# A change to a kernel

A Trainium2 kernel in raw Bass. Each change is traced through the code before it is run; then its result is given, and at the end why.

## The inputs

From the reference program:

~~~python
kernel_name = 'mk_adj_preln_d1_adj_r2_6c73da'
_drawn_inputs = setup_inputs
def setup_inputs(seed: int=0):
    np.random.seed(seed)
    _w = jnp.asarray
    def _rec_inputs():
        import jax
        import jax.numpy as jnp
        _gk = jax.random.key(seed)
        x = -0.0005207 + 1.001 * jax.random.normal(jax.random.fold_in(_gk, 1), (16, 512, 128), jnp.float32)
        _a = jax.random.bernoulli(jax.random.fold_in(_gk, 2), 0.03125, (16, 512, 512))
        _a = jnp.logical_or(_a, jnp.swapaxes(_a, -1, -2))
        _a = jnp.logical_or(_a, jnp.eye(512, dtype=bool))
        _af = _a.astype(jnp.float32)
        _af = _af * jax.random.uniform(jax.random.fold_in(_gk, 3), (16, 512, 512), jnp.float32, 0.05, 1)
        adj = _af
        return (x, adj)
    x, adj = _rec_inputs()
    def _L0_gnn_setup():
        import jax, jax.numpy as jnp
        import numpy as np
        B, N, F = (8, 512, 128)
        OUT, REL = (128, 16)
        NADJ = 7
        key = jax.random.key(seed)
        k0, k1, k2, k3, k4 = jax.random.split(key, 5)
        features = jax.random.normal(k0, (B, N, F), dtype=jnp.float32)
        A1 = jax.random.uniform(k1, (B, N, N), dtype=jnp.float32)
        A2 = jax.random.uniform(k2, (B, N, N), dtype=jnp.float32)
        W = jax.random.normal(k3, (NADJ, F + REL, OUT), dtype=jnp.float32) * 0.05
        W_edges = jnp.ones((NADJ, REL), dtype=jnp.float32)
        b = jax.random.uniform(k4, (N, OUT), dtype=jnp.float32, minval=-0.05, maxval=0.05)
        return {'features': features, 'A1': A1, 'A2': A2, 'W': W, 'W_edges': W_edges, 'b': b}
    _L0_gnn_all = _L0_gnn_setup()
    _L0_gnn_in = {k: v for k, v in _L0_gnn_all.items() if k in ('W', 'W_edges', 'b')}
    del _L0_gnn_all
    return {'x': x, 'adj': adj, 'L0_gnn_W': _L0_gnn_in['W'], 'L0_gnn_W_edges': _L0_gnn_in['W_edges'], 'L0_gnn_b': _L0_gnn_in['b']}
def setup_inputs(seed=0):
    import zlib
    import numpy as np
    out = dict(_drawn_inputs(seed))
    spreads = {'L0_gnn_W_edges': (1.0, 0.2)}
    factors = {'L0_gnn_b': 8.0}
    for name, (base, spread) in spreads.items():
        noise = np.random.default_rng([zlib.crc32(name.encode()), seed]).standard_normal(out[name].shape)
        drawn = base * np.exp(spread * noise) if base else spread * noise
        out[name] = jnp.asarray(drawn.astype(out[name].dtype))
    for name, factor in factors.items():
        out[name] = (out[name] * factor).astype(out[name].dtype)
    return out
~~~

## The kernel

This version passes the check below. Parts that the changes do not touch are left out, as marked.

~~~python
from contextlib import ExitStack
import concourse.bass as bass
from concourse import mybir
def gnn_layer(nc, x, adj, W, W_edges, bias, out):
    fp32 = mybir.dt.float32
    fp32r = mybir.dt.float32r
    ALU = mybir.AluOpType
    ACT = mybir.ActivationFunctionType
    B, N, F = x.shape
    R, FE, O = W.shape
    REL = FE - F
    P = 128
    C = N // P
    EPS = 1e-5
    W_DVE = R // 2
    WARM = 8
    FWD, BWD, EYE = (0, 1), (3, 4), (2, 5, 6)
    ORDER = (*EYE, *FWD, *BWD)
    BANK = {EYE[0]: 0, EYE[1]: 1, FWD[0]: 2, FWD[1]: 0, BWD[0]: 2, BWD[1]: 0, EYE[2]: 1}
    SUMS_BANK = 1
    S = 2 * C
    PAIRS = B // 2
    HALF = N // 2
    ctx = ExitStack()
    with ctx:
        def sb(name, shape, dt=fp32):
            return ctx.enter_context(nc.sbuf_tensor(name, shape, dt))
        def bank(name):
            return ctx.enter_context(nc.psum_tensor(name, [P, N], fp32))
        def sem(name):
            return ctx.enter_context(nc.semaphore(name))
        def pair(make, name, *args):
            return [make(f"{name}{q}", *args) for q in range(2)]
        ident = sb("ident", [P, P])
# ... lines 35 to 37 left out
        w_lo = sb("w_lo", [P, R, O], fp32r)
        we_sb = sb("we_sb", [R * REL, O])
        wedge = sb("wedge", [R * REL, 1])
        own_relation = sb("own_relation", [R * REL, R])
        wedge_cols = sb("wedge_cols", [R * REL, R])
        c_col = sb("c_col", [P, R])
        bias_sb = sb("bias_sb", [P, C, O])
        warm = sb("warm", [P, N], fp32r)
        a_sb = pair(sb, "a_sb", [P, C, N])
        a_hi = pair(sb, "a_hi", [P, C, N], fp32r)
        a_lo = pair(sb, "a_lo", [P, C, N], fp32r)
        at_hi = pair(sb, "at_hi", [P, C, N], fp32r)
        at_lo = pair(sb, "at_lo", [P, C, N], fp32r)
        x_sb = pair(sb, "x_sb", [P, C, F])
        xb_sb = pair(sb, "xb_sb", [P, C, F])
        h_sb = pair(sb, "h_sb", [P, C, F])
        h_hi = pair(sb, "h_hi", [P, C, F], fp32r)
        h_lo = pair(sb, "h_lo", [P, C, F], fp32r)
        ht_hi = pair(sb, "ht_hi", [P, N], fp32r)
        ht_lo = pair(sb, "ht_lo", [P, N], fp32r)
        stats = pair(sb, "stats", [P, C, 6])
# ... lines 59 to 65 left out
        sum_all = pair(sb, "sum_all", [P, 2, N])
        fwd_hi = sb("fwd_hi", [P, N], fp32r)
        fwd_lo = sb("fwd_lo", [P, N], fp32r)
        bwd_hi = sb("bwd_hi", [P, N], fp32r)
        bwd_lo = sb("bwd_lo", [P, N], fp32r)
        best = pair(sb, "best", [P, N])
        o_sb = pair(sb, "o_sb", [P, C, O])
        at_ps = pair(bank, "at_ps")
        turn_ps = bank("turn_ps")
        fwd_ps = bank("fwd_ps")
        bwd_ps = bank("bwd_ps")
        rel_ps = [bank(f"rel_ps{i}") for i in range(3)]
        sums_dram = [nc.dram_tensor(f"sums_dram{q}", [S, P], fp32, kind="Internal").ap() for q in range(2)]
        def at_bank(b, i):
            return rel_ps[i] if isinstance(b, int) and b == 0 and i < 2 else at_ps[i % 2]
        w_loaded, we_loaded, wedge_loaded, bias_loaded = (
            sem(s) for s in ("w_loaded", "we_loaded", "wedge_loaded", "bias_loaded"))
        a_loaded = [[sem(f"a_loaded{q}_{j}") for j in range(C)] for q in range(2)]
        x_loaded = pair(sem, "x_loaded")
        out_stored = pair(sem, "out_stored")
        sums_stored, sums_spread = pair(sem, "sums_stored"), pair(sem, "sums_spread")
        ident_zeroed, ident_ready, consts_ready = sem("ident_zeroed"), sem("ident_ready"), sem("consts_ready")
        warm_zeroed = sem("warm_zeroed")
        own_relation_ready, wedge_cols_ready = sem("own_relation_ready"), sem("wedge_cols_ready")
        h0_ready, h0_hi_ready, h0_lo_ready = sem("h0_ready"), sem("h0_hi_ready"), sem("h0_lo_ready")
# ... lines 91 to 94 left out
        h_ready, h_hi_ready, h_lo_ready = sem("h_ready"), sem("h_hi_ready"), sem("h_lo_ready")
        h_turned, ht_hi_ready, ht_lo_ready = sem("h_turned"), sem("ht_hi_ready"), sem("ht_lo_ready")
# ... lines 97 to 100 left out
        at_lo_ready = [sem(f"at_lo_ready{i}") for i in range(C)]
        sums_turned, sum_rows_ready = sem("sums_turned"), sem("sum_rows_ready")
        xb_ready = sem("xb_ready")
# ... lines 104 to 107 left out
        joined = [sem(f"joined{r}") for r in range(R)]
        best_turned, out_ready = sem("best_turned"), sem("out_ready")
        half_filled, half_done, half_joined, half_turned, half_out_ready = (
            sem(s) for s in ("half_filled", "half_done", "half_joined", "half_turned", "half_out_ready"))
        def wait(eng, semaphore, count):
            if not isinstance(count, int) or count > 0:
                eng.wait_ge(semaphore, count)
        def after(k, q):
            return (k, 1) if q == 0 else (k + 1, 0)
        def before(k, q):
            return (k, 0) if q == 1 else (k - 1, 1)
        def is_batch(b, n):
            return isinstance(b, int) and b == n
        def rel_bank(b, r):
            return rel_ps[2] if isinstance(b, int) and b == 0 and r == EYE[1] else rel_ps[BANK[r]]
        def later_batches(eng, step):
            step(0, 1, 2)
            with eng.Fori(1, PAIRS - 1) as k:
                step(k, 0, 2)
                step(k, 1, 2)
            step(PAIRS - 1, 0, 1)
            step(PAIRS - 1, 1, 0)
        block = ctx.enter_context(nc.Block())
        @block.sync
        def _(sp):
            def load_x(k, q):
                sp.dma_start(x_sb[q][:], x[2 * k + q, :, :].rearrange("(j p) f -> p j f", p=P)).then_inc(x_loaded[q], 16)
            def load_a(k, q, j):
                sp.dma_start(a_sb[q][:, j, :], adj[2 * k + q, j * P:(j + 1) * P, :]).then_inc(a_loaded[q][j], 16)
            def reload_x(k, q):
                b = 2 * k + q
                sp.wait_ge(h_ready, b + 1)
                sp.wait_ge(xb_ready, b + 1)
                load_x(k + 1, q)
            def reload_a(k, q):
                b = 2 * k + q
                sp.wait_ge(a_turned[C - 1], b + 1)
                for j in range(C):
                    sp.wait_ge(a_lo_ready[j], b + 1)
                    load_a(k + 1, q, j)
            def spread_sums(k, q):
                b = 2 * k + q
                sp.wait_ge(sum_rows_ready, b + 1)
                sp.dma_start(sums_dram[q][:, :], sum_rows[q][:]).then_inc(sums_stored[q], 16)
                sp.wait_ge(sums_stored[q], 16 * (k + 1))
                sp.dma_start(sum_all[q][:].rearrange("p t n -> p (t n)"),
                             sums_dram[q].rearrange("s p -> (s p)").unsqueeze(0).to_broadcast([P, 2 * N])
                             ).then_inc(sums_spread[q], 16)
            def store(k, q):
                sp.wait_ge(out_ready, 2 * k + q + 1)
                sp.dma_start(out[2 * k + q, :, :].rearrange("(j p) o -> p j o", p=P), o_sb[q][:]).then_inc(out_stored[q], 16)
            def step(k, q, more, stored=True):
                if stored:
                    store(k - 1, q)
                if more:
                    reload_x(k, q)
                    reload_a(k, q)
                spread_sums(k, q)
            load_x(0, 0)
            for j in range(C):
                load_a(0, 0, j)
            sp.wait_ge(a_loaded[0][0], 16)
            load_x(0, 1)
            sp.dma_start(w_sb[:], W[:, 0:F, :].rearrange("r f o -> f r o")).then_inc(w_loaded, 16)
            for j in range(C):
                load_a(0, 1, j)
            sp.dma_start(we_sb[:], W[:, F:FE, :]).then_inc(we_loaded, 16)
            with nc.allow_non_contiguous_dma(reason="a few hundred bytes, once"):
                sp.dma_start(wedge[:], W_edges.rearrange("r (d one) -> (r d) one", one=1)).then_inc(wedge_loaded, 16)
            sp.dma_start(bias_sb[:], bias.rearrange("(j p) o -> p j o", p=P)).then_inc(bias_loaded, 16)
            step(0, 0, True, stored=False)
            step(0, 1, True, stored=False)
            with sp.Fori(1, PAIRS - 1) as k:
                step(k, 0, True)
                step(k, 1, True)
            step(PAIRS - 1, 0, False)
            step(PAIRS - 1, 1, False)
            store(PAIRS - 1, 0)
            for half, (ready, count) in enumerate(((half_out_ready, 1), (out_ready, B))):
                sp.wait_ge(ready, count)
                sp.dma_start(out[B - 1, half * HALF:(half + 1) * HALF, :].rearrange("(j p) o -> p j o", p=P),
                             o_sb[1][:, half * C // 2:(half + 1) * C // 2, :]).then_inc(out_stored[1], 16)
            sp.wait_ge(out_stored[0], 16 * PAIRS)
            sp.wait_ge(out_stored[1], 16 * (PAIRS + 1))
        @block.gpsimd
        def _(pool):
            def reciprocal_std(k, q):
                b = 2 * k + q
                pool.wait_ge(mean_var_ready, b + 1)
                wait(pool, h_ready, b - 1)
                pool.tensor_tensor(var_eps[q][:], mean_var[q][:, :, 1], eps[:], ALU.add)
                pool.tensor_tensor(neg_mean[q][:], mean_var[q][:, :, 0], minus_one[:], ALU.mult).then_inc(ve_ready, 1)
                pool.wait_ge(ve_ready, b + 1)
                pool.tensor_tensor(rstd[q][:], var_eps[q][:], minus_half[:], ALU.pow).then_inc(rstd_ready, 1)
                pool.wait_ge(rstd_ready, b + 1)
                pool.tensor_tensor(shift[q][:], neg_mean[q][:], rstd[q][:], ALU.mult).then_inc(shift_ready, 1)
            def split_a(k, q, j):
                b = 2 * k + q
                pool.wait_ge(a_hi_ready[j], b + 1)
                wait(pool, bwd_done, b - 1)
                pool.tensor_tensor(a_lo[q][:, j, :], a_sb[q][:, j, :], a_hi[q][:, j, :].bitcast(fp32),
                                   ALU.subtract).then_inc(a_lo_ready[j], 1)
            def split_h(k, q):
                b = 2 * k + q
                pool.wait_ge(h_hi_ready, b + 1)
                wait(pool, fwd_done, b - 1)
                wait(pool, bwd_done, b - 1)
                pool.tensor_tensor(h_lo[q][:], h_sb[q][:], h_hi[q][:].bitcast(fp32),
                                   ALU.subtract).then_inc(h_lo_ready, 1)
            def add_bias(k, q):
                b = 2 * k + q
                pool.wait_ge(x_loaded[q], 16 * (k + 1))
                wait(pool, out_ready, b - 1)
                pool.tensor_tensor(xb_sb[q][:], x_sb[q][:], bias_sb[:], ALU.add).then_inc(xb_ready, 1)
            def first_step():
                ahead = (0, 1)
                split_a(0, 0, 2)
                split_a(0, 0, 3)
                reciprocal_std(*ahead)
                pool.wait_ge(w_hi_ready, 1)
                pool.tensor_tensor(w_lo[:, W_DVE:, :], w_sb[:, W_DVE:, :], w_hi[:, W_DVE:, :].bitcast(fp32),
                                   ALU.subtract).then_inc(w_lo_ready, 1)
                pool.wait_ge(bias_loaded, 16)
                add_bias(0, 0)
            def step(k, q, left):
                if is_batch(2 * k + q, 1):
                    split_a(k, q, 0)
                    reciprocal_std(*after(k, q))
                    split_a(k, q, 1)
                    split_a(k, q, 2)
                    split_a(k, q, 3)
                    add_bias(k, q)
                else:
                    if left:
                        reciprocal_std(*after(k, q))
                    add_bias(k, q)
                    split_a(k, q, 2)
                    split_a(k, q, 3)
                if left:
                    ahead = after(k, q)
                    split_h(*ahead)
                    split_a(*ahead, 0)
                    split_a(*ahead, 1)
            pool.memset(ident[:], 0.0).then_inc(ident_zeroed, 1)
            pool.memset(minus_half[:], -0.5)
            pool.memset(eps[:], EPS)
# ... lines 254 to 256 left out
                               pattern=[[-1, P]], channel_multiplier=1).then_inc(ident_ready, 1)
            pool.wait_ge(consts_ready, 1)
            pool.wait_ge(ve_ready, 1)
            pool.tensor_tensor(rstd[0][:], var_eps[0][:], minus_half[:], ALU.pow).then_inc(rstd_ready, 1)
            first_step()
            later_batches(pool, step)
        @block.scalar
        def _(act):
            def round_a(k, q, j):
                b = 2 * k + q
                act.wait_ge(a_loaded[q][j], 16 * (k + 1))
                wait(act, bwd_done, b - 1)
                wait(act, sums_turned, b - 1)
                act.activation(a_hi[q][:, j, :], a_sb[q][:, j, :], ACT.Copy,
                               accum_out=sums[q][:, 0, j:j + 1]).then_inc(a_hi_ready[j], 1)
            def round_at(k, q, i):
                b = 2 * k + q
                act.wait_ge(a_turned[i], b + 1)
                wait(act, fwd_done, b - 1)
                wait(act, sums_turned, b - 1)
                act.activation(at_hi[q][:, i, :], at_bank(b, i)[:], ACT.Copy,
                               accum_out=sums[q][:, 1, i:i + 1]).then_inc(at_hi_ready[i], 1)
            def normalise(k, q):
                b = 2 * k + q
                act.wait_ge(x_loaded[q], 16 * (k + 1))
                act.wait_ge(shift_ready, b + 1)
                wait(act, h_lo_ready, b - 1)
                wait(act, h_turned, b - 1)
                for j in range(C):
                    last = act.activation(h_sb[q][:, j, :], x_sb[q][:, j, :], ACT.Relu,
                                          bias=shift[q][:, j:j + 1], scale=rstd[q][:, j:j + 1])
                last.then_inc(h_ready, 1)
            def round_ht(k, q):
                b = 2 * k + q
                act.wait_ge(h_turned, b + 1)
                wait(act, rel_done[EYE[-1]], b - 1)
                act.activation(ht_hi[q][:], turn_ps[:], ACT.Copy).then_inc(ht_hi_ready, 1)
            def round_fwd(k, q):
                b = 2 * k + q
                act.wait_ge(fwd_done, b + 1)
                wait(act, rel_done[FWD[-1]], b)
                act.activation(fwd_hi[:], fwd_ps[:], ACT.Copy).then_inc(fwd_hi_ready, 1)
            def round_bwd(k, q):
                b = 2 * k + q
                act.wait_ge(bwd_done, b + 1)
                wait(act, rel_done[BWD[-1]], b)
                act.activation(bwd_hi[:], bwd_ps[:], ACT.Copy).then_inc(bwd_hi_ready, 1)
            def take_sums(k, q, turned_ps=rel_ps[SUMS_BANK]):
# ... lines 305 to 318 left out
            def first_step():
                ahead = (0, 1)
                act.wait_ge(w_loaded, 16)
                act.activation(w_hi[:], w_sb[:], ACT.Copy).then_inc(w_hi_ready, 1)
                take_sums(0, 0)
                round_at(*ahead, 0)
                round_at(*ahead, 1)
                normalise(*ahead)
                act.wait_ge(c_ready, 1)
                join_first(0, 0)
                round_fwd(0, 0)
                round_ht(*ahead)
                round_at(*ahead, 2)
                round_at(*ahead, 3)
                round_a(*ahead, 0)
                round_a(*ahead, 1)
            def step(k, q, left):
                b = 2 * k + q
                prev = before(k, q)
                second = is_batch(b, 1)
                if not second:
                    round_at(k, q, 2)
                    round_at(k, q, 3)
                if not left:
                    take_sums(k, q, at_ps[0])
                join_first(k, q)
                if second:
                    act.wait_ge(joined[EYE[1]], b)
                else:
                    act.wait_ge(joined[BWD[0]], b - 1)
                fill(*prev, FWD[0], rel_ps[BANK[FWD[0]]], filled[FWD[0]])
                if second:
                    round_a(k, q, 2)
                act.wait_ge(joined[EYE[0]], b + 1)
                fill(*prev, FWD[1], rel_ps[BANK[FWD[1]]], filled[FWD[1]])
                if second:
                    round_a(k, q, 3)
                    round_bwd(*prev)
                if left:
                    ahead = after(k, q)
                    normalise(*ahead)
                act.wait_ge(joined[FWD[0]], b)
                fill(*prev, BWD[0], rel_ps[BANK[BWD[0]]], filled[BWD[0]])
                if left:
                    round_at(*ahead, 0)
                    take_sums(k, q)
                act.wait_ge(joined[FWD[1]], b)
                fill(*prev, BWD[1], rel_ps[BANK[BWD[1]]], filled[BWD[1]])
                if left:
                    round_at(*ahead, 1)
                    round_ht(*ahead)
                    round_fwd(k, q)
                    for j in range(C):
                        round_a(*ahead, j)
                    round_bwd(k, q)
                else:
                    round_fwd(k, q)
            act.wait_ge(consts_ready, 1)
            act.activation(neg_mean[1][:], minus_one[:], ACT.Copy)
            def normalise_chunk(j):
                act.activation(h_sb[0][:, j, :], x_sb[0][:, j, :], ACT.Relu, bias=shift[0][:, j:j + 1],
                               scale=rstd[0][:, j:j + 1]).then_inc(h_ready if j == C - 1 else h0_ready, 1)
# ... lines 381 to 406 left out
        def _(dve):
            def moments(k, q):
                dve.wait_ge(x_loaded[q], 16 * (k + 1))
                for j in range(C):
                    last = dve.bn_stats(stats[q][:, j, :], x_sb[q][:, j, :])
                last.then_inc(bn_done, 1)
            def mean_and_variance(q):
                for j in range(C):
                    last = dve.bn_aggr(mean_var[q][:, j, :], stats[q][:, j, :])
                last.then_inc(mean_var_ready, 1)
            def round_h(k, q):
                b = 2 * k + q
                dve.wait_ge(h_ready, b + 1)
                wait(dve, fwd_done, b - 1)
                wait(dve, bwd_done, b - 1)
                dve.tensor_copy(h_hi[q][:], h_sb[q][:]).then_inc(h_hi_ready, 1)
            def split_at(k, q, i):
                b = 2 * k + q
                dve.wait_ge(at_hi_ready[i], b + 1)
                wait(dve, fwd_done, b - 1)
                dve.tensor_tensor(at_lo[q][:, i, :], at_bank(b, i)[:], at_hi[q][:, i, :].bitcast(fp32),
                                  ALU.subtract).then_inc(at_lo_ready[i], 1)
            def split_ht(k, q):
                b = 2 * k + q
                dve.wait_ge(ht_hi_ready, b + 1)
                wait(dve, rel_done[EYE[-1]], b - 1)
                dve.tensor_tensor(ht_lo[q][:], turn_ps[:], ht_hi[q][:].bitcast(fp32),
                                  ALU.subtract).then_inc(ht_lo_ready, 1)
            def split_fwd(k, q):
                dve.wait_ge(fwd_hi_ready, 2 * k + q + 1)
                dve.tensor_tensor(fwd_lo[:], fwd_ps[:], fwd_hi[:].bitcast(fp32),
                                  ALU.subtract).then_inc(fwd_lo_ready, 1)
            def split_bwd(k, q):
                dve.wait_ge(bwd_hi_ready, 2 * k + q + 1)
                dve.tensor_tensor(bwd_lo[:], bwd_ps[:], bwd_hi[:].bitcast(fp32),
                                  ALU.subtract).then_inc(bwd_lo_ready, 1)
            def join(k, q, r, held=None):
                b = 2 * k + q
                held = rel_bank(b, r) if held is None else held
                dve.wait_ge(rel_done[r], b + 1)
                dve.wait_ge(joined[ORDER[ORDER.index(r) - 1]], b + 1)
                if r in EYE:
                    dve.scalar_tensor_tensor(out=best[q][:], in0=held[:], scalar=c_col[:, r:r + 1],
                                             in1=best[q][:], op0=ALU.add, op1=ALU.max).then_inc(joined[r], 1)
                else:
                    dve.tensor_tensor(best[q][:], held[:], best[q][:], ALU.max).then_inc(joined[r], 1)
            def finish(k, q):
                b = 2 * k + q
                dve.wait_ge(best_turned, b + 1)
                dve.wait_ge(xb_ready, b + 1)
                wait(dve, out_stored[q], 16 * k)
                dve.tensor_tensor(o_sb[q][:].rearrange("p j o -> p (j o)"), turn_ps[:],
                                  xb_sb[q][:].rearrange("p j o -> p (j o)"), ALU.add).then_inc(out_ready, 1)
            def first_step():
                ahead = (0, 1)
                dve.wait_ge(w_hi_ready, 1)
                dve.tensor_tensor(w_lo[:, :W_DVE, :], w_sb[:, :W_DVE, :], w_hi[:, :W_DVE, :].bitcast(fp32),
                                  ALU.subtract).then_inc(w_lo_ready, 1)
                dve.wait_ge(own_relation_ready, 1)
                dve.wait_ge(wedge_loaded, 16)
                dve.tensor_tensor(wedge_cols[:], wedge[:].to_broadcast([R * REL, R]), own_relation[:],
                                  ALU.mult).then_inc(wedge_cols_ready, 1)
                split_at(*ahead, 0)
                split_at(*ahead, 1)
                dve.wait_ge(c_multiplied, 1)
                dve.tensor_copy(c_col[:], rel_ps[0][:, 0:R]).then_inc(c_ready, 1)
                round_h(*ahead)
                dve.wait_ge(h_hi_ready, 2)
                dve.tensor_tensor(h_lo[1][:], h_sb[1][:], h_hi[1][:].bitcast(fp32),
                                  ALU.subtract).then_inc(h_lo_ready, 1)
                split_fwd(0, 0)
                split_ht(*ahead)
                split_at(*ahead, 2)
                join(0, 0, EYE[1])
                join(0, 0, EYE[2])
                moments(1, 0)
                dve.wait_ge(bn_done, 3)
                mean_and_variance(0)
                split_at(*ahead, 3)
            def step(k, q, left):
                b = 2 * k + q
                prev = before(k, q)
                if not is_batch(b, 1):
                    finish(k - 1, q)
                    split_at(k, q, 2)
                    split_at(k, q, 3)
                split_bwd(*prev)
                join(k, q, EYE[1])
                join(*prev, FWD[0])
                if left:
                    ahead = after(k, q)
                    round_h(*ahead)
                join(*prev, FWD[1])
                if left:
                    split_at(*ahead, 0)
                if left > 1:
                    moments(k + 1, q)
                join(*prev, BWD[0])
                if left > 1:
                    dve.wait_ge(bn_done, b + 3)
                if left:
                    split_at(*ahead, 1)
                if left > 1:
                    mean_and_variance(q)
                join(*prev, BWD[1])
                if left:
                    split_ht(*ahead)
                join(k, q, EYE[2])
                split_fwd(k, q)
            dve.memset(warm[:].bitcast(fp32), 0.0).then_inc(warm_zeroed, 1)
            dve.wait_ge(ident_ready, 1)
            dve.tensor_reduce(own_relation[:], ident[0:R * REL, 0:R * REL].rearrange("p (r d) -> p r d", d=REL),
                              mybir.AxisListType.X, ALU.add).then_inc(own_relation_ready, 1)
            moments(0, 0)
            dve.wait_ge(bn_done, 1)
            mean_and_variance(0)
            dve.wait_ge(mean_var_ready, 1)
            dve.wait_ge(consts_ready, 1)
            dve.tensor_tensor(var_eps[0][:], mean_var[0][:, :, 1], eps[:], ALU.add).then_inc(ve_ready, 1)
            def split_a(j):
                dve.wait_ge(a_hi_ready[j], 1)
                dve.tensor_tensor(a_lo[0][:, j, :], a_sb[0][:, j, :], a_hi[0][:, j, :].bitcast(fp32),
                                  ALU.subtract).then_inc(a_lo_ready[j], 1)
            def round_h_chunk(j):
                last = j == C - 1
                dve.wait_ge(h_ready if last else h0_ready, 1 if last else j + 1)
                dve.tensor_copy(h_hi[0][:, j, :], h_sb[0][:, j, :]).then_inc(h_hi_ready if last else h0_hi_ready, 1)
            def split_h_chunk(j):
                last = j == C - 1
                dve.wait_ge(h_hi_ready if last else h0_hi_ready, 1 if last else j + 1)
                dve.tensor_tensor(h_lo[0][:, j, :], h_sb[0][:, j, :], h_hi[0][:, j, :].bitcast(fp32),
                                  ALU.subtract).then_inc(h_lo_ready if last else h0_lo_ready, 1)
            split_a(0)
            dve.wait_ge(rstd_ready, 1)
# ... lines 541 to 551 left out
            split_ht(0, 0)
            first_step()
            later_batches(dve, step)
            k, q = PAIRS - 1, 1
            split_bwd(k, q)
            join(k, q, FWD[0])
            finish(k, 0)
            join(k, q, FWD[1])
            join(k, q, BWD[0], fwd_ps)
            dve.wait_ge(joined[BWD[0]], B)
            for half, (held, done, count, after_it) in enumerate(((rel_ps[BANK[EYE[2]]], half_done, 1, half_joined),
                                                                  (bwd_ps, rel_done[BWD[1]], B, joined[BWD[1]]))):
                cols = slice(half * HALF, (half + 1) * HALF)
                dve.wait_ge(done, count)
                dve.tensor_tensor(best[q][:, cols], held[:, cols], best[q][:, cols], ALU.max).then_inc(after_it, 1)
            dve.wait_ge(xb_ready, B)
            dve.wait_ge(out_stored[1], 16 * (PAIRS - 1))
            for half, (turned, count, after_it) in enumerate(((half_turned, 1, half_out_ready),
                                                              (best_turned, B, out_ready))):
                cols = slice(half * HALF, (half + 1) * HALF)
                dve.wait_ge(turned, count)
                dve.tensor_tensor(o_sb[1][:].rearrange("p j o -> p (j o)")[:, cols], at_ps[half][:, cols],
                                  xb_sb[1][:].rearrange("p j o -> p (j o)")[:, cols], ALU.add).then_inc(after_it, 1)
        @block.tensor
        def _(pe):
            def turn_a(k, q, i):
                b = 2 * k + q
                if i == 0:
                    for j in range(C):
                        pe.wait_ge(a_loaded[q][j], 16 * (k + 1))
                if i >= 2:
                    pe.wait_ge(at_lo_ready[i - 2], b + 1)
                else:
                    pe.wait_ge(at_lo_ready[i + 2], b)
                for j in range(C):
                    last = pe.transpose(at_bank(b, i)[:, j * P:(j + 1) * P], a_sb[q][:, j, i * P:(i + 1) * P], ident[:])
                last.then_inc(a_turned[i], 1)
            def turn_h(k, q):
                b = 2 * k + q
                pe.wait_ge(h_ready, b + 1)
                if isinstance(b, int) and b == 1:
                    pe.wait_ge(ht_lo_ready, 1)
                else:
                    wait(pe, out_ready, b - 2)
                    wait(pe, ht_lo_ready, b)
                for j in range(C):
                    last = pe.transpose(turn_ps[:, j * P:(j + 1) * P], h_sb[q][:, j, :], ident[:])
                last.then_inc(h_turned, 1)
            def turn_sums(k, q, to=rel_ps[SUMS_BANK]):
                b = 2 * k + q
                pe.wait_ge(a_hi_ready[C - 1], b + 1)
                pe.wait_ge(at_hi_ready[C - 1], b + 1)
                if is_batch(b, 0):
                    pe.wait_ge(at_lo_ready[1], 1)
                pe.transpose(to[0:S, 0:P], sums[q][:].rearrange("p t c -> p (t c)"), ident[:]).then_inc(sums_turned, 1)
            def turn_best(k, q, ht_count):
                b = 2 * k + q
                pe.wait_ge(joined[ORDER[-1]], b + 1)
                pe.wait_ge(ht_lo_ready, ht_count)
                for j in range(C):
                    last = pe.transpose(turn_ps[:, j * P:(j + 1) * P], best[q][:, j * P:(j + 1) * P], ident[:])
                last.then_inc(best_turned, 1)
            def passes(out, w_hi_, w_lo_, m_hi, m_lo, start, stop, onto=False):
                pe.matmul(out, w_hi_, m_hi, start=start, stop=False, skip_group_check=onto)
                pe.matmul(out, w_hi_, m_lo, start=False, stop=False, skip_group_check=onto)
                return pe.matmul(out, w_lo_, m_hi, start=False, stop=stop, skip_group_check=onto)
            def bwd(k, q, j):
                b = 2 * k + q
# ... lines 620 to 625 left out
                if j == 0:
                    wait(pe, bwd_lo_ready, b)
                pe.wait_ge(a_hi_ready[j], b + 1)
                pe.wait_ge(a_lo_ready[j], b + 1)
                last = passes(bwd_ps[:], h_hi[q][:, j, :], h_lo[q][:, j, :], a_hi[q][:, j, :], a_lo[q][:, j, :],
                              j == 0, j == C - 1)
                if j == C - 1:
                    last.then_inc(bwd_done, 1)
            def fwd(k, q, i):
                b = 2 * k + q
                if i == 0:
                    pe.wait_ge(h_hi_ready, b + 1)
                    pe.wait_ge(h_lo_ready, b + 1)
                    wait(pe, fwd_lo_ready, b)
                pe.wait_ge(at_hi_ready[i], b + 1)
                pe.wait_ge(at_lo_ready[i], b + 1)
                last = passes(fwd_ps[:], h_hi[q][:, i, :], h_lo[q][:, i, :], at_hi[q][:, i, :], at_lo[q][:, i, :],
                              i == 0, i == C - 1)
                if i == C - 1:
                    last.then_inc(fwd_done, 1)
            def eye(k, q, r):
                b = 2 * k + q
                if r == EYE[0]:
                    pe.wait_ge(ht_hi_ready, b + 1)
                    pe.wait_ge(ht_lo_ready, b + 1)
                    if is_batch(b, 1):
                        pe.wait_ge(joined[EYE[0]], 1)
                    else:
                        wait(pe, joined[BWD[1]], b - 1)
                elif r == EYE[1]:
                    wait(pe, joined[EYE[2]], b)
# ... lines 657 to 662 left out
            def along(k, q, r, to=None):
                b = 2 * k + q
                to = rel_ps[BANK[r]] if to is None else to
                pe.wait_ge(filled[r], b + 1)
                if r in FWD:
                    hi, lo = fwd_hi, fwd_lo
                    pe.wait_ge(fwd_hi_ready, b + 1)
                    pe.wait_ge(fwd_lo_ready, b + 1)
                else:
                    hi, lo = bwd_hi, bwd_lo
                    pe.wait_ge(bwd_hi_ready, b + 1)
                    pe.wait_ge(bwd_lo_ready, b + 1)
                passes(to[:], w_hi[:, r, :], w_lo[:, r, :], hi[:], lo[:], False, True, onto=True).then_inc(rel_done[r], 1)
            def first_step():
                ahead = (0, 1)
                bwd(0, 0, 0)
                bwd(0, 0, 1)
                turn_h(0, 0)
                bwd(0, 0, 2)
                fwd(0, 0, 0)
                bwd(0, 0, 3)
                turn_sums(0, 0)
                turn_a(*ahead, 0)
                fwd(0, 0, 1)
                fwd(0, 0, 2)
                turn_a(*ahead, 1)
                fwd(0, 0, 3)
                pe.wait_ge(we_loaded, 16)
                pe.wait_ge(wedge_cols_ready, 1)
                pe.matmul(rel_ps[0][:, 0:R], we_sb[:], wedge_cols[:], start=True, stop=True).then_inc(c_multiplied, 1)
                pe.wait_ge(w_hi_ready, 1)
                pe.wait_ge(w_lo_ready, 2)
                pe.wait_ge(c_ready, 1)
                eye(0, 0, EYE[0])
                eye(0, 0, EYE[1])
                turn_h(*ahead)
                eye(0, 0, EYE[2])
                turn_a(*ahead, 2)
                turn_a(*ahead, 3)
            def step(k, q, left):
                b = 2 * k + q
                ahead, prev = after(k, q), before(k, q)
                fwd(k, q, 0)
                eye(k, q, EYE[0])
                fwd(k, q, 1)
                if not left:
                    pe.wait_ge(at_lo_ready[2], B)
                    turn_sums(k, q, at_ps[0])
                eye(k, q, EYE[1])
                fwd(k, q, 2)
                along(*prev, FWD[0])
                fwd(k, q, 3)
                along(*prev, FWD[1])
                if left:
                    turn_a(*ahead, 0)
                    turn_a(*ahead, 1)
                    turn_h(*ahead)
                    pe.wait_ge(joined[EYE[1]], b + 1)
                    turn_sums(k, q)
                bwd(k, q, 0)
                along(*prev, BWD[0])
                bwd(k, q, 1)
                along(*prev, BWD[1])
                bwd(k, q, 2)
                eye(k, q, EYE[2])
                bwd(k, q, 3)
                if left:
                    turn_a(*ahead, 2)
                    turn_a(*ahead, 3)
                    turn_best(*prev, b + 2)
            pe.wait_ge(warm_zeroed, 1)
            for _ in range(WARM):
                pe.matmul(rel_ps[2][:], warm[:, 0:P], warm[:], start=True, stop=True)
            pe.wait_ge(ident_ready, 1)
            for j in range(C):
                pe.wait_ge(a_loaded[0][j], 16)
                for i in range(C):
                    last = pe.transpose(at_bank(0, i)[:, j * P:(j + 1) * P], a_sb[0][:, j, i * P:(i + 1) * P], ident[:])
                    if j == C - 1:
                        last.then_inc(a_turned[i], 1)
            first_step()
            later_batches(pe, step)
            k, q = PAIRS - 1, 1
            along(k, q, FWD[0])
            turn_best(k, 0, B)
            along(k, q, FWD[1])
            along(k, q, BWD[0], fwd_ps)
            r = BWD[1]
            for half, (to, ready, count, done) in enumerate(((rel_ps[BANK[EYE[2]]], half_filled, 1, half_done),
                                                             (bwd_ps, filled[r], B, rel_done[r]))):
                cols = slice(half * HALF, (half + 1) * HALF)
                pe.wait_ge(ready, count)
                passes(to[:, cols], w_hi[:, r, :], w_lo[:, r, :], bwd_hi[:, cols], bwd_lo[:, cols],
                       False, True, onto=True).then_inc(done, 1)
            pe.wait_ge(at_lo_ready[3], B)
            pe.wait_ge(sum_rows_ready, B)
            for half, (ready, count, after_it) in enumerate(((half_joined, 1, half_turned),
                                                             (joined[r], B, best_turned))):
                pe.wait_ge(ready, count)
                for j in range(half * C // 2, (half + 1) * C // 2):
                    last = pe.transpose(at_ps[half][:, j * P:(j + 1) * P], best[q][:, j * P:(j + 1) * P], ident[:])
                last.then_inc(after_it, 1)
_INS = ["x", "adj", "L0_gnn_W", "L0_gnn_W_edges", "L0_gnn_b"]
def kernel(**inputs):
    import numpy as np
    import concourse.bacc as bacc
    from concourse import mybir
    from concourse.bass_utils import run_bass_kernel_spmd
    nc = bacc.Bacc("TRN2", target_bir_lowering=False, num_devices=1)
    arrays, args = {}, []
    for name in _INS:
        a = np.ascontiguousarray(inputs[name])
        arrays[f"in_{name}"] = a
        args.append(nc.dram_tensor(f"in_{name}", a.shape, mybir.dt.from_np(a.dtype), kind="ExternalInput").ap())
    out = nc.dram_tensor("out", inputs["x"].shape, mybir.dt.float32, kind="ExternalOutput").ap()
    gnn_layer(nc, *args, out)
    r = run_bass_kernel_spmd(nc, [arrays], core_ids=[0])
    return r.results[0]["out"]
~~~

## The check

Each version is built for the chip and then run in the instruction-level simulator with its race detector on. The run must end, and the outputs must be finite and agree with the reference within bounds. A version can fail by a data race, a semaphore race, a deadlock, NaN or inf, wrong values, a read of memory that it has not written, or a refusal by the build. The simulator fills memory that was never written with NaN and refuses most reads of bytes that still belong to an earlier tile.

## Change 1, to the kernel above

~~~diff
--- before.py
+++ after.py
@@ -19,6 +19,8 @@
     BANK = {EYE[0]: 0, EYE[1]: 1, FWD[0]: 2, FWD[1]: 0, BWD[0]: 2, BWD[1]: 0, EYE[2]: 1}
     SUMS_BANK = 1
     S = 2 * C
+    Q = 32
+    G = P // Q
     PAIRS = B // 2
     HALF = N // 2
     ctx = ExitStack()
@@ -41,7 +43,7 @@
         own_relation = sb("own_relation", [R * REL, R])
         wedge_cols = sb("wedge_cols", [R * REL, R])
         c_col = sb("c_col", [P, R])
-        bias_sb = sb("bias_sb", [P, C, O])
+        bias_sb = sb("bias_sb", [P, N])
         warm = sb("warm", [P, N], fp32r)
         a_sb = pair(sb, "a_sb", [P, C, N])
         a_hi = pair(sb, "a_hi", [P, C, N], fp32r)
@@ -49,7 +51,8 @@
         at_hi = pair(sb, "at_hi", [P, C, N], fp32r)
         at_lo = pair(sb, "at_lo", [P, C, N], fp32r)
         x_sb = pair(sb, "x_sb", [P, C, F])
-        xb_sb = pair(sb, "xb_sb", [P, C, F])
+        xp_sb = pair(sb, "xp_sb", [P, N])
+        xb_sb = pair(sb, "xb_sb", [P, N])
         h_sb = pair(sb, "h_sb", [P, C, F])
         h_hi = pair(sb, "h_hi", [P, C, F], fp32r)
         h_lo = pair(sb, "h_lo", [P, C, F], fp32r)
@@ -69,7 +72,8 @@
         bwd_hi = sb("bwd_hi", [P, N], fp32r)
         bwd_lo = sb("bwd_lo", [P, N], fp32r)
         best = pair(sb, "best", [P, N])
-        o_sb = pair(sb, "o_sb", [P, C, O])
+        turned = pair(sb, "turned", [P, N])
+        o_sb = pair(sb, "o_sb", [P, N])
         at_ps = pair(bank, "at_ps")
         turn_ps = bank("turn_ps")
         fwd_ps = bank("fwd_ps")
@@ -81,7 +85,7 @@
         w_loaded, we_loaded, wedge_loaded, bias_loaded = (
             sem(s) for s in ("w_loaded", "we_loaded", "wedge_loaded", "bias_loaded"))
         a_loaded = [[sem(f"a_loaded{q}_{j}") for j in range(C)] for q in range(2)]
-        x_loaded = pair(sem, "x_loaded")
+        x_loaded, xp_loaded = pair(sem, "x_loaded"), pair(sem, "xp_loaded")
         out_stored = pair(sem, "out_stored")
         sums_stored, sums_spread = pair(sem, "sums_stored"), pair(sem, "sums_spread")
         ident_zeroed, ident_ready, consts_ready = sem("ident_zeroed"), sem("ident_ready"), sem("consts_ready")
@@ -132,13 +136,24 @@
         def _(sp):
             def load_x(k, q):
                 sp.dma_start(x_sb[q][:], x[2 * k + q, :, :].rearrange("(j p) f -> p j f", p=P)).then_inc(x_loaded[q], 16)
+            def by_blocks(nodes):
+                return nodes.rearrange("(c n) (g f) -> g n c f", n=Q, f=Q)
+            def load_by_blocks(to, nodes, loaded):
+                for g in range(G):
+                    sp.dma_start(to[g * Q:(g + 1) * Q, :].rearrange("n (c f) -> n c f", f=Q),
+                                 by_blocks(nodes)[g]).then_inc(loaded, 16)
+            def store_by_blocks(nodes, held, cols, stored):
+                for g in range(G):
+                    sp.dma_start(by_blocks(nodes)[g],
+                                 held[g * Q:(g + 1) * Q, cols].rearrange("n (c f) -> n c f", f=Q)).then_inc(stored, 16)
             def load_a(k, q, j):
                 sp.dma_start(a_sb[q][:, j, :], adj[2 * k + q, j * P:(j + 1) * P, :]).then_inc(a_loaded[q][j], 16)
             def reload_x(k, q):
-                b = 2 * k + q
-                sp.wait_ge(h_ready, b + 1)
-                sp.wait_ge(xb_ready, b + 1)
+                sp.wait_ge(h_ready, 2 * k + q + 1)
                 load_x(k + 1, q)
+            def reload_xp(k, q):
+                sp.wait_ge(xb_ready, 2 * k + q + 1)
+                load_by_blocks(xp_sb[q], x[2 * k + 2 + q, :, :], xp_loaded[q])
             def reload_a(k, q):
                 b = 2 * k + q
                 sp.wait_ge(a_turned[C - 1], b + 1)
@@ -155,14 +170,18 @@
                              ).then_inc(sums_spread[q], 16)
             def store(k, q):
                 sp.wait_ge(out_ready, 2 * k + q + 1)
-                sp.dma_start(out[2 * k + q, :, :].rearrange("(j p) o -> p j o", p=P), o_sb[q][:]).then_inc(out_stored[q], 16)
+                store_by_blocks(out[2 * k + q, :, :], o_sb[q], slice(0, N), out_stored[q])
             def step(k, q, more, stored=True):
-                if stored:
-                    store(k - 1, q)
+                if isinstance(k, int) and k == 0 and q == 0:
+                    spread_sums(k, q)
                 if more:
                     reload_x(k, q)
                     reload_a(k, q)
-                spread_sums(k, q)
+                    reload_xp(k, q)
+                if stored:
+                    store(k - 1, q)
+                if not (isinstance(k, int) and k == 0 and q == 0):
+                    spread_sums(k, q)
             load_x(0, 0)
             for j in range(C):
                 load_a(0, 0, j)
@@ -174,7 +193,9 @@
             sp.dma_start(we_sb[:], W[:, F:FE, :]).then_inc(we_loaded, 16)
             with nc.allow_non_contiguous_dma(reason="a few hundred bytes, once"):
                 sp.dma_start(wedge[:], W_edges.rearrange("r (d one) -> (r d) one", one=1)).then_inc(wedge_loaded, 16)
-            sp.dma_start(bias_sb[:], bias.rearrange("(j p) o -> p j o", p=P)).then_inc(bias_loaded, 16)
+            load_by_blocks(bias_sb, bias, bias_loaded)
+            for q in range(2):
+                load_by_blocks(xp_sb[q], x[q, :, :], xp_loaded[q])
             step(0, 0, True, stored=False)
             step(0, 1, True, stored=False)
             with sp.Fori(1, PAIRS - 1) as k:
@@ -185,10 +206,10 @@
             store(PAIRS - 1, 0)
             for half, (ready, count) in enumerate(((half_out_ready, 1), (out_ready, B))):
                 sp.wait_ge(ready, count)
-                sp.dma_start(out[B - 1, half * HALF:(half + 1) * HALF, :].rearrange("(j p) o -> p j o", p=P),
-                             o_sb[1][:, half * C // 2:(half + 1) * C // 2, :]).then_inc(out_stored[1], 16)
-            sp.wait_ge(out_stored[0], 16 * PAIRS)
-            sp.wait_ge(out_stored[1], 16 * (PAIRS + 1))
+                cols = slice(half * HALF, (half + 1) * HALF)
+                store_by_blocks(out[B - 1, cols, :], o_sb[1], cols, out_stored[1])
+            sp.wait_ge(out_stored[0], G * 16 * PAIRS)
+            sp.wait_ge(out_stored[1], G * 16 * (PAIRS + 1))
         @block.gpsimd
         def _(pool):
             def reciprocal_std(k, q):
@@ -216,9 +237,15 @@
                                    ALU.subtract).then_inc(h_lo_ready, 1)
             def add_bias(k, q):
                 b = 2 * k + q
-                pool.wait_ge(x_loaded[q], 16 * (k + 1))
+                pool.wait_ge(xp_loaded[q], G * 16 * (k + 1))
                 wait(pool, out_ready, b - 1)
-                pool.tensor_tensor(xb_sb[q][:], x_sb[q][:], bias_sb[:], ALU.add).then_inc(xb_ready, 1)
+                pool.tensor_tensor(xb_sb[q][:], xp_sb[q][:], bias_sb[:], ALU.add).then_inc(xb_ready, 1)
+            def finish(k, q):
+                b = 2 * k + q
+                pool.wait_ge(best_turned, b + 1)
+                pool.wait_ge(xb_ready, b + 1)
+                wait(pool, out_stored[q], G * 16 * k)
+                pool.tensor_tensor(o_sb[q][:], turned[q][:], xb_sb[q][:], ALU.add).then_inc(out_ready, 1)
             def first_step():
                 ahead = (0, 1)
                 split_a(0, 0, 2)
@@ -227,8 +254,9 @@
                 pool.wait_ge(w_hi_ready, 1)
                 pool.tensor_tensor(w_lo[:, W_DVE:, :], w_sb[:, W_DVE:, :], w_hi[:, W_DVE:, :].bitcast(fp32),
                                    ALU.subtract).then_inc(w_lo_ready, 1)
-                pool.wait_ge(bias_loaded, 16)
+                pool.wait_ge(bias_loaded, G * 16)
                 add_bias(0, 0)
+                add_bias(*ahead)
             def step(k, q, left):
                 if is_batch(2 * k + q, 1):
                     split_a(k, q, 0)
@@ -236,10 +264,10 @@
                     split_a(k, q, 1)
                     split_a(k, q, 2)
                     split_a(k, q, 3)
-                    add_bias(k, q)
                 else:
                     if left:
                         reciprocal_std(*after(k, q))
+                    finish(k - 1, q)
                     add_bias(k, q)
                     split_a(k, q, 2)
                     split_a(k, q, 3)
@@ -260,6 +288,7 @@
             pool.tensor_tensor(rstd[0][:], var_eps[0][:], minus_half[:], ALU.pow).then_inc(rstd_ready, 1)
             first_step()
             later_batches(pool, step)
+            finish(PAIRS - 1, 0)
         @block.scalar
         def _(act):
             def round_a(k, q, j):
@@ -450,13 +479,11 @@
                                              in1=best[q][:], op0=ALU.add, op1=ALU.max).then_inc(joined[r], 1)
                 else:
                     dve.tensor_tensor(best[q][:], held[:], best[q][:], ALU.max).then_inc(joined[r], 1)
-            def finish(k, q):
-                b = 2 * k + q
-                dve.wait_ge(best_turned, b + 1)
-                dve.wait_ge(xb_ready, b + 1)
-                wait(dve, out_stored[q], 16 * k)
-                dve.tensor_tensor(o_sb[q][:].rearrange("p j o -> p (j o)"), turn_ps[:],
-                                  xb_sb[q][:].rearrange("p j o -> p (j o)"), ALU.add).then_inc(out_ready, 1)
+            def turn_best(k, q):
+                b = 2 * k + q
+                dve.wait_ge(joined[ORDER[-1]], b + 1)
+                wait(dve, out_ready, b - 1)
+                dve.transpose(turned[q][:], best[q][:]).then_inc(best_turned, 1)
             def first_step():
                 ahead = (0, 1)
                 dve.wait_ge(w_hi_ready, 1)
@@ -487,7 +514,6 @@
                 b = 2 * k + q
                 prev = before(k, q)
                 if not is_batch(b, 1):
-                    finish(k - 1, q)
                     split_at(k, q, 2)
                     split_at(k, q, 3)
                 split_bwd(*prev)
@@ -513,6 +539,7 @@
                     split_ht(*ahead)
                 join(k, q, EYE[2])
                 split_fwd(k, q)
+                turn_best(*prev)
             dve.memset(warm[:].bitcast(fp32), 0.0).then_inc(warm_zeroed, 1)
             dve.wait_ge(ident_ready, 1)
             dve.tensor_reduce(own_relation[:], ident[0:R * REL, 0:R * REL].rearrange("p (r d) -> p r d", d=REL),
@@ -555,7 +582,6 @@
             k, q = PAIRS - 1, 1
             split_bwd(k, q)
             join(k, q, FWD[0])
-            finish(k, 0)
             join(k, q, FWD[1])
             join(k, q, BWD[0], fwd_ps)
             dve.wait_ge(joined[BWD[0]], B)
@@ -565,13 +591,14 @@
                 dve.wait_ge(done, count)
                 dve.tensor_tensor(best[q][:, cols], held[:, cols], best[q][:, cols], ALU.max).then_inc(after_it, 1)
             dve.wait_ge(xb_ready, B)
-            dve.wait_ge(out_stored[1], 16 * (PAIRS - 1))
-            for half, (turned, count, after_it) in enumerate(((half_turned, 1, half_out_ready),
-                                                              (best_turned, B, out_ready))):
+            dve.wait_ge(out_stored[1], G * 16 * (PAIRS - 1))
+            for half, (joined_, count, turned_, ready) in enumerate(((half_joined, 1, half_turned, half_out_ready),
+                                                                     (joined[BWD[1]], B, best_turned, out_ready))):
                 cols = slice(half * HALF, (half + 1) * HALF)
-                dve.wait_ge(turned, count)
-                dve.tensor_tensor(o_sb[1][:].rearrange("p j o -> p (j o)")[:, cols], at_ps[half][:, cols],
-                                  xb_sb[1][:].rearrange("p j o -> p (j o)")[:, cols], ALU.add).then_inc(after_it, 1)
+                dve.wait_ge(joined_, count)
+                dve.transpose(turned[q][:, cols], best[q][:, cols]).then_inc(turned_, 1)
+                dve.wait_ge(turned_, 1 if half == 0 else B)
+                dve.tensor_tensor(o_sb[q][:, cols], turned[q][:, cols], xb_sb[q][:, cols], ALU.add).then_inc(ready, 1)
         @block.tensor
         def _(pe):
             def turn_a(k, q, i):
@@ -589,11 +616,7 @@
             def turn_h(k, q):
                 b = 2 * k + q
                 pe.wait_ge(h_ready, b + 1)
-                if isinstance(b, int) and b == 1:
-                    pe.wait_ge(ht_lo_ready, 1)
-                else:
-                    wait(pe, out_ready, b - 2)
-                    wait(pe, ht_lo_ready, b)
+                wait(pe, ht_lo_ready, b)
                 for j in range(C):
                     last = pe.transpose(turn_ps[:, j * P:(j + 1) * P], h_sb[q][:, j, :], ident[:])
                 last.then_inc(h_turned, 1)
@@ -604,13 +627,6 @@
                 if is_batch(b, 0):
                     pe.wait_ge(at_lo_ready[1], 1)
                 pe.transpose(to[0:S, 0:P], sums[q][:].rearrange("p t c -> p (t c)"), ident[:]).then_inc(sums_turned, 1)
-            def turn_best(k, q, ht_count):
-                b = 2 * k + q
-                pe.wait_ge(joined[ORDER[-1]], b + 1)
-                pe.wait_ge(ht_lo_ready, ht_count)
-                for j in range(C):
-                    last = pe.transpose(turn_ps[:, j * P:(j + 1) * P], best[q][:, j * P:(j + 1) * P], ident[:])
-                last.then_inc(best_turned, 1)
             def passes(out, w_hi_, w_lo_, m_hi, m_lo, start, stop, onto=False):
                 pe.matmul(out, w_hi_, m_hi, start=start, stop=False, skip_group_check=onto)
                 pe.matmul(out, w_hi_, m_lo, start=False, stop=False, skip_group_check=onto)
@@ -729,7 +745,6 @@
                 if left:
                     turn_a(*ahead, 2)
                     turn_a(*ahead, 3)
-                    turn_best(*prev, b + 2)
             pe.wait_ge(warm_zeroed, 1)
             for _ in range(WARM):
                 pe.matmul(rel_ps[2][:], warm[:, 0:P], warm[:], start=True, stop=True)
@@ -744,7 +759,6 @@
             later_batches(pe, step)
             k, q = PAIRS - 1, 1
             along(k, q, FWD[0])
-            turn_best(k, 0, B)
             along(k, q, FWD[1])
             along(k, q, BWD[0], fwd_ps)
             r = BWD[1]
@@ -754,14 +768,6 @@
                 pe.wait_ge(ready, count)
                 passes(to[:, cols], w_hi[:, r, :], w_lo[:, r, :], bwd_hi[:, cols], bwd_lo[:, cols],
                        False, True, onto=True).then_inc(done, 1)
-            pe.wait_ge(at_lo_ready[3], B)
-            pe.wait_ge(sum_rows_ready, B)
-            for half, (ready, count, after_it) in enumerate(((half_joined, 1, half_turned),
-                                                             (joined[r], B, best_turned))):
-                pe.wait_ge(ready, count)
-                for j in range(half * C // 2, (half + 1) * C // 2):
-                    last = pe.transpose(at_ps[half][:, j * P:(j + 1) * P], best[q][:, j * P:(j + 1) * P], ident[:])
-                last.then_inc(after_it, 1)
 _INS = ["x", "adj", "L0_gnn_W", "L0_gnn_W_edges", "L0_gnn_b"]
 def kernel(**inputs):
     import numpy as np
~~~

### Trace

1. The diff in order.
- Constants: `Q = 32`, `G = 4`.
- Buffers: `bias_sb`, `xb_sb`, `o_sb` become [128, 512]. New pairs `xp_sb` and `turned`. New semaphores `xp_loaded`.
- SP: block loads and stores of four DMAs each. `reload_x` loses its `xb_ready` wait. `reload_xp` is new. `step` is reordered. Final counts become multiples of `G * 16`.
- Pool: `add_bias` reads `xp_sb`, and batch 1's call moves to `first_step`. `finish` moves here from DVE, with a trailing `finish(PAIRS - 1, 0)`.
- DVE: `turn_best` uses `dve.transpose`. `finish` is removed. The tail transposes and adds in halves.
- PE: `turn_best` and the tail transposes are removed. `turn_h` loses its `out_ready` wait.

2. Does the layout agree? `best` holds features on partitions and nodes on columns. The Trainium skill's Vector engine page says that the DVE transpose works on independent 32×32 blocks and not on the full square. So `turned[32g+n, 32c+f] = best[32g+f, 32c+n]`, which is feature 32g+f of node 32c+n. `"(c n) (g f) -> g n c f"` puts exactly that element at partition 32g+n, column 32c+f. With N = 512, c runs over 16. Each tail half has 256 rows and 256 columns, so c runs over 8 on both sides. `xp_sb` and `bias_sb` use the same map. Values agree.

3. Operands and space. Pool's `finish` reads `turned` and `xb_sb`, both SBUF. No Pool operand is in PSUM. DVE's transpose is SBUF to SBUF, fp32, with both dimensions multiples of 32. The DMAs have contiguous runs of 32 floats and step partitions in dim 0 only. Growth is 8 KiB per partition, which is small.

4. DMA counts. Four DMAs of 16 share a semaphore, which is dangerous only if a partial count is used. `add_bias` waits for 64(k+1). The next group is issued only after `xb_ready >= b + 1`, so no later group fills the count. Bias waits for 64. `finish(k, q)` waits for 64k, so `o_sb[q]` has been stored k times. For q = 1 the tail gives 64(PAIRS-1) + 2·64 = 64(PAIRS+1), as waited for. These counts close.

5. Is `x_sb` safe after the `xb_ready` wait is dropped? Its readers are now `bn_stats` and `normalise`. `normalise` follows `shift_ready`, which follows `mean_var_ready`, which follows the statistics. `h_ready` comes after the last activation. `xp_sb` is guarded by `xb_ready`.

6. `turned` and `xb_sb` reuse. DVE's `turn_best` for batch b waits for `out_ready` at b-1, so batch b-2's add has finished. For b = 2 that is 1. `add_bias` of batch b waits for the same count. For the tail, `turned[1]` was last read by the add of batch B-3. Pool's `add_bias` of B-1 waits for `out_ready >= B-2` and then raises `xb_ready` to B, which DVE waits for before the tail transposes. Are increments up to B-2 all Pool's? DVE's tail increment comes after `xb_ready >= B`, so yes.

7. `turn_ps`. Only `turn_h` writes it now. It waits for `ht_lo_ready >= b`, so the previous batch's DVE read is done, and that follows the ACT read. The removed `out_ready` wait guarded only the old `finish`. The removed tail waits on `at_lo_ready[3]` and `sum_rows_ready` guarded `at_ps`, which the tail no longer writes.

8. The removed PE `turn_best` also held PE behind `joined[BWD[1]]` and `ht_lo_ready`. The next step's `eye(EYE[0])` waits for both itself: at batch b it asks for `joined[BWD[1]] >= b - 1` and `ht_lo_ready >= b + 1`. Bank 0 keeps its guard. The rest of `eye`, and parts of `bwd`, `fill`, `join_first` and `take_sums`, are left out; how `join_first` protects `best` is not visible, though `best_turned` still announces the end of its read.

9. Can the engines block? Batch 0: SP runs `spread_sums(0, 0)` before `reload_x`. Its `sum_rows_ready` comes from ACT's `first_step`, which precedes any need for batch 2's x to proceed. `reload_xp` waits for `xb_ready` 1 and 2, both from Pool's `first_step`, and their loads are in the SP prologue. Middle batch 6: Pool's `finish` of batch 4 waits for `best_turned >= 5`, given at the end of DVE's step 5. That step's last needs are `a_lo` of batch 5 (Pool step 5) and ACT and PE work of step 5, none of it in Pool step 6. SP's step 6 then sees `xb_ready` 7, stores batch 4, and spreads batch 6, used in step 7. Last: DVE's step for B-1 gives `best_turned = B-1`, which releases Pool's trailing `finish`. No cycle appears in the printed lines.

10. Who increments `out_ready`? Previously every increment came from DVE in queue order. Now Pool makes increments 1 to B-1, and DVE's tail makes the last through `(joined[BWD[1]], B, best_turned, out_ready)`. Is DVE's increment ordered after Pool's trailing `finish(PAIRS - 1, 0)`?
- - DVE tail waits, by line: `bwd_hi_ready` B, `xb_ready` B, `out_stored[1]` at 64(PAIRS-1), `joined`, the rel/half counts and its own turned counts.
- `xb_ready` B is raised by `add_bias(PAIRS - 1, 1)`, which is queued on Pool before the trailing `finish`.
- `out_stored[1]` at 64(PAIRS-1) covers batch B-3's store, queued on SP before `store(PAIRS - 1, 0)`.
- DVE's last `turn_best` waits for `out_ready` only at B-3.
- The trailing `finish` announces itself only through `out_ready`. The only wait for B-1 is SP's.

11. The consequence. With the count at B-2, both Pool's increment for batch B-2 and DVE's for batch B-1 may be pending. SP's `store(PAIRS - 1, 0)` does `sp.wait_ge(out_ready, B-1)`. If DVE comes first, the wait passes and SP reads `o_sb[0]` while Pool may still be writing it. DVE needs nothing from SP beyond batch B-3's store, so nothing excludes that order. With likely timing Pool comes well first, since DVE has several joins left, so the values would probably be right; the order is still unproven. The contrast is `w_lo_ready`: two engines also raise it unordered, but PE waits for the full 2. Here B-1 is a partial count that either increment can meet. The wait for B is a full count and is sound.

12. Weighing. Layout, operands, DMA counts, buffer reuse and progress all close on printed lines. The remaining fault is `out_ready`, shared by Pool and DVE with a wait at B-1 that different increments can satisfy. The possible conflict on `o_sb[0]` is its effect and needs a rare schedule, whereas the unordered increments exist on every schedule. The forecast is a semaphore race on `out_ready` near the end.

Verdict before the run: it fails with a semaphore race (chance of passing: 12 in 100).

### Result

The version failed with a semaphore race.

~~~text
SemaphoreRace: DVE (I-1330) increments semaphore 194:out_ready from 15 to 16 and is not ordered after SP (I-322)'s wait for it >= 15, which can be met by Pool (I-539) (incremented it to 15) and also by this update: on hardware the wait may pass after either.
~~~

## Trying a fix

Steps 10 and 11 found it: I-539 is Pool's trailing `finish(PAIRS - 1, 0)`, raising `out_ready` to 15; I-1330 is DVE's last add, raising it to 16; I-322 is SP's wait in `store(PAIRS - 1, 0)`. DVE must wait for 15 first.

~~~diff
--- before.py
+++ after.py
@@ -592,4 +592,5 @@
                 dve.tensor_tensor(best[q][:, cols], held[:, cols], best[q][:, cols], ALU.max).then_inc(after_it, 1)
             dve.wait_ge(xb_ready, B)
+            dve.wait_ge(out_ready, B - 1)
             dve.wait_ge(out_stored[1], G * 16 * (PAIRS - 1))
             for half, (joined_, count, turned_, ready) in enumerate(((half_joined, 1, half_turned, half_out_ready),
~~~

Before DVE's increment only Pool can raise `out_ready` to 15, so the new wait orders I-1330 after all increments that SP's wait counts. The risk is a deadlock: Pool's trailing `finish` needs `best_turned` at 15, from DVE's last `turn_best` ahead of the tail, `xb_ready` at 15, and batch 12's store. None needs the DVE tail. A second fault, or a left-out line relying on the removed waits, remains possible. Chance of passing: 88 in 100.

The patched version passed the check.

The pass confirms that `dve.wait_ge(out_ready, B - 1)` removes the race without a deadlock; the version was not run on a chip. It cures the fault with more order than needed: placed before the loop, it also holds both transposes and the first half's add behind Pool's trailing `finish`. The wait could stand just before the second add. "DVE must wait for 15 first" is too strong: ordering DVE's increment after SP's wait, or giving DVE its own semaphore, would also remove the race.

## Why change 1 failed

With increments of 1, as here, an increment that a wait does not count must be ordered after that wait or after the increments counted. Before the change, DVE's in-order queue gave every `out_ready` increment that order; splitting them between two engines lost it.

A chip could be harmed: the semaphore carries only a count, so SP could store `o_sb[0]` before Pool had written batch 14. This needs a rare schedule; it was not run.

The trace in hindsight. Step 10 decided it, and step 11 named SP's wait at B-1. Recounted, one clause of step 11 is false: that DVE needs nothing from SP beyond batch B-3's store. SP's `spread_sums(PAIRS - 1, 1)` is queued after that store, and step 9 itself has each spread used in the following step, here likely by the left-out fills that PE awaits through `filled[r]` before DVE's tail joins. That spread is still queued before `store(PAIRS - 1, 0)`, so it does not order DVE after SP's wait and the conclusion stands. Step 9 on `sum_rows_ready` and step 7 on `at_ps` lean partly on `take_sums`, whose body is left out; step 8 says that `join_first` and parts of `eye` are unseen. The patched version passed with the layout, the DMA counts and the queue orders unchanged, which settles those doubts for the simulator only.

To carry over. When a change splits the increments of a counting semaphore, each of 1, between engines, for example by leaving a peeled last iteration on the old one, check every wait below the full count: each increment that the wait does not count must be ordered after that wait or after the increments that the wait counts, or go to a semaphore of its own.
